# A change to a kernel

A Trainium2 kernel in raw Bass. Each change is traced through the code before it is run; then its result is given, and at the end why.

## The inputs

The reference program's inputs, by name, type and shape:

~~~text
L0_attn_x: float32 [2, 2048, 256]
L0_attn_Wq: float32 [256, 512]
L0_attn_Wk: float32 [256, 512]
L0_attn_Wv: float32 [256, 256]
L0_attn_Wg: float32 [256, 256]
L0_attn_Wgk1: float32 [256, 16]
L0_attn_Wgk2: float32 [16, 512]
L0_attn_bgk2: float32 [512]
L0_attn_Wo: float32 [256, 256]
L0_attn_gnw: float32 [64]
L0_ffn_Win: float32 [256, 64]
L0_ffn_bin_: float32 [64]
L0_ffn_W1: float32 [64, 16]
L0_ffn_b1: float32 [64, 16]
L0_ffn_W2: float32 [64, 16]
L0_ffn_b2: float32 [64]
L0_ffn_Wout: float32 [64, 256]
L0_ffn_bout: float32 [256]
L0_c: float32 [2, 256]
L0_wmod: float32 [256, 1536]
L1_attn_in_proj_w: float32 [1024, 256]
L1_attn_conv_w: float32 [512, 1, 4]
L1_attn_conv_b: float32 [512]
L1_attn_x_proj_w: float32 [96, 512]
L1_attn_dt_head_w: float32 [512, 64]
L1_attn_dt_head_b: float32 [512]
L1_attn_out_proj_w: float32 [256, 512]
L1_attn_D: float32 [512]
L1_ffn_gate_w: float32 [8, 256]
L1_ffn_w1: float32 [8, 256, 1024]
L1_ffn_w2: float32 [8, 1024, 256]
L1_c: float32 [2, 256]
L1_wmod: float32 [256, 1536]
~~~

## The kernel

This version passes the check below. Parts that the changes do not touch are left out, as marked.

~~~python
from collections import namedtuple
from contextlib import ExitStack
import itertools
import numpy as np
import concourse.bass as bass
from concourse import mybir
F32 = mybir.dt.float32
BF16 = mybir.dt.bfloat16
U32 = mybir.dt.uint32
I32 = mybir.dt.int32
F32R = mybir.dt.float32r
ALU = mybir.AluOpType
ACT = mybir.ActivationFunctionType
AX_X = mybir.AxisListType.X
P = 128
B, T, D = 2, 2048, 256
DC = D // P
TB = 256
NB = B * T // TB
BPB = T // TB
NT = TB // P
H, DK, DV, LR = 4, 128, 64, 16
CH = 64
NCH = TB // CH
GN = 16.0
FM, FI = 64, 16
FJ = FI // 2
DI, DS, DR, DCV = 512, 16, 64, 4
DT = DI // P
E, F = 8, 1024
K = 2 * T // E
NL = B * E
TT = T // P
LB = E * TT
LT = B * LB
SL = K // P
FT = F // P
BITS = 30
LOOKS = BITS // 2
SUMS = LOOKS + 4
PARTS = 5
WQ = 2 * DC * F // K
EPS = 1e-5
XBUF = 4
LRQ = 32
KV_SCALE = 2.0 ** -12
SLOTS = 8
STEPS = 64
AT = dict(
# ... lines 50 to 59 left out
PER_BLOCK = dict(
# ... lines 61 to 74 left out
def shape_constants():
# ... lines 76 to 84 left out
    c["causal"] = np.tile(causal * 1.0, (1, 4))
# ... lines 86 to 88 left out
    c["iota"] = np.tile(i, (P, 1))
# ... lines 90 to 93 left out
    c["bitsf"] = np.tile(bits.reshape(-1), (P, 1))
    return {k: np.ascontiguousarray(v, dtype=np.float32) for k, v in c.items()}
def layout(sizes):
    at, off = {}, 0
    for name, w in sizes:
        at[name] = (off, w)
        off += w
    return at, off
FIXED_SIZES = [("ident", P), ("ones", P), ("headones", P), ("upto", P), ("causal", 4 * CH), ("row64", 1)]
CONST_SIZES = FIXED_SIZES + [("samelist", P), ("segbefore", P), ("iota", P),
               ("token", 2 * NL * TT), ("bitsf", 3 * (BITS // 2))]
WEIGHT_SIZES = [("wq", DC * H * DK), ("wk", DC * H * DK), ("wv", DC * H * DV), ("wg", DC * H * DV),
# ... lines 106 to 109 left out
FOLD_SIZES = [("c0", DC * B), ("c1", DC * B), ("wo", DC * D), ("wout2", D), ("bout", D), ("outproj", DT * D)]
CONST_AT, CONST_W = layout(CONST_SIZES)
FIXED_W = layout(FIXED_SIZES)[1]
WEIGHT_AT, WEIGHT_W = layout(WEIGHT_SIZES)
FOLD_AT, FOLD_W = layout(FOLD_SIZES)
SEL_TILES = [("samelist", P, F32), ("segbefore", P, F32), ("iota", P, F32), ("token", 2 * LT, F32), ("bitsf", 3 * LOOKS, F32),
# ... lines 116 to 121 left out
SEL_AT, SEL_W = layout([(name, n) for name, n, _ in SEL_TILES])
EARLY_CONSTS = SEL_AT["prob"][0]
NEAR = 2 * TT
BANK_AT, _ = layout([("sums", P), ("bitsu", 3 * LOOKS), ("step", 1), ("one", 1), ("red", TT), ("a", P), ("b", P)])
class Selection:
    def __init__(self, nc, sem, home, scores, ones_s, ident_s):
        self.nc, self.sem, self.scores, self.ones_s, self.ident_s = nc, sem, scores, ones_s, ident_s
        self.steps_done = 0
        def tile(name, dt):
            a, n = SEL_AT[name]
            whole = home[:, a:a + n]
            return whole if dt == F32 else whole.bitcast(dt)
# ... lines 134 to 148 left out
    def scores_of(self, b):
        return self.scores[:, b * LB:(b + 1) * LB]
    def act_exp(self, act, b):
        act.wait_ge(self.sem("const2_in"), 16)
        act.wait_ge(self.sem("centred"), b + 1)
        at = slice(b * LB, (b + 1) * LB)
        act.activation(self.value[:, 0:2, at], self.token[:, :, at], ACT.Copy)
        act.activation(self.prob, self.scores_of(b), ACT.Exp).then_inc(self.sem("prob_exp"), 1)
    def pe_step(self, pe, b, n, bank):
        sem, cnt = self.sem, self.cnt
        pe.wait_ge(sem("selected"), b * SUMS + n)
        if n == 1:
            last = pe.transpose(bank[:, 0:P], self.pl[:, b * LB:(b + 1) * LB], self.ident_s)
        elif n <= LOOKS + 1:
            last = pe.matmul(bank[:, 0:3], self.samelist, cnt[:, :], start=True, stop=True)
# ... lines 164 to 168 left out
        else:
            last = pe.transpose(bank[:, 0:P], self.run, self.ident_s)
        last.then_inc(sem("sel_sums"), 1)
    def dve_step(self, dve, b, n, bank):
        sem, seg, thr, cand, cnt = self.sem, self.seg, self.thr, self.cand, self.cnt
        above, equal, marked = (self.hit[:, j, :] for j in range(3))
        at = slice(b * LB, (b + 1) * LB)
        def scratch(name, dt=F32):
            a, w = BANK_AT[name]
            return bank[:, a:a + w] if dt == F32 else bank[:, a:a + w].bitcast(dt)
        bitsu, step, red = scratch("bitsu", U32), scratch("step", U32), scratch("red")
        def do(instruction):
            self.steps_done += 1
            instruction.then_inc(sem("sel_step"), 1)
            dve.wait_ge(sem("sel_step"), self.steps_done)
        def look(i):
            do(dve.tensor_tensor(cand, thr.broadcast_to([P, 3]), bitsu[:, i * 3:i * 3 + 3], ALU.bitwise_or))
            for j in range(3):
                last = dve.tensor_scalar(self.hit[:, j, :], seg, cand[:, j:j + 1].bitcast(F32), 0.0, ALU.is_ge,
                                         ALU.add, accum_out=cnt[:, j:j + 1])
            last.then_inc(sem("selected"), 1)
        def settle(i):
            do(dve.tensor_scalar(self.passed, bank[:, 0:3], float(K), self.bitsf[:, i * 3:i * 3 + 1], ALU.is_ge, ALU.mult))
            with self.nc.allow_low_precision(reason="at most 3 at two bits: exact"):
                do(dve.tensor_reduce(step, self.passed, AX_X, ALU.add))
            do(dve.tensor_tensor(thr, thr, step, ALU.bitwise_or))
        def value_part(n):
            part, value = scratch("a"), self.value[:, :, at]
            if n < 3:
                do(dve.tensor_copy(value[:, 2 + n, :], part))
            if n < 2:
                do(dve.tensor_tensor(part, part, value[:, 2 + n, :], ALU.subtract))
# ... lines 201 to 260 left out
    def near(self, bank):
        a, w = BANK_AT["b"]
        return bank[:, 0:NEAR], bank[:, a:a + w].rearrange("p (n c) -> p n c", c=SL)
    def place(self, dve, k, bank=None):
        if k >= 2:
            dve.wait_ge(self.sem("slot_mm"), k - 1)
        at = slice(k * TT, (k + 1) * TT)
        lo, quarter = (self.lo, self.quarter) if bank is None else self.near(bank)
        dve.tensor_tensor(
            self.entries[:, k % 2],
            self.value[:, :, at].rearrange("p a t -> p t a").unsqueeze(3).broadcast_to([P, TT, PARTS, SL]),
            quarter[:, at, :].unsqueeze(2).broadcast_to([P, TT, PARTS, SL]), ALU.mult)
        dve.tensor_tensor(self.onehot[:, k % 2], self.iota.unsqueeze(1).broadcast_to([P, TT, P]),
                          lo[:, at].unsqueeze(2).broadcast_to([P, TT, P]), ALU.is_equal)\
            .then_inc(self.sem("onehot"), 1)
    def pe_slots(self, pe, k, bank):
        pe.wait_ge(self.sem("onehot"), k + 1)
        if k >= 1:
            pe.wait_ge(self.sem("ids"), k)
        for t in range(TT):
            last = pe.matmul(bank[:, 0:PARTS * SL], self.onehot[:, k % 2, t, :], self.entries[:, k % 2, t],
                             start=(t == 0), stop=(t == TT - 1))
        last.then_inc(self.sem("slot_mm"), 1)
    def slots(self, dve, k, bank):
        sums = bank[:, 0:PARTS * SL].rearrange("p (a c) -> p c a", c=SL)
        dve.wait_ge(self.sem("slot_mm"), k + 1)
        with self.nc.allow_low_precision(reason="whole numbers below 2 ** 24: exact"):
            dve.tensor_reduce(self.ids[:, k * SL:(k + 1) * SL], sums[:, :, 0:2], AX_X, ALU.add)
        dve.tensor_reduce(self.gates[:, k * SL:(k + 1) * SL], sums[:, :, 2:PARTS], AX_X, ALU.add)\
            .then_inc(self.sem("ids"), 1)
    def gather(self, pool, k, xg, xn_d):
        pool.wait_ge(self.sem("ids"), k + 1)
        for s in range(SL):
            pool.indirect_dma_start(
                xg[:, k % 2, s, :], None, xn_d[0:(k // E + 1) * T, :],
                bass.IndirectOffsetOnAxis(ap=self.ids[:, k * SL + s:k * SL + s + 1], axis=0))\
                .then_inc(self.sem(f"rows_in{k % 2}"), 16)
def load_half(sp, sem, k, n, w_in, w_ds):
    name, w_d = w_ds[n]
    if k >= 1:
        sp.wait_ge(sem("w_split"), (k - 1) * WQ + (n + 1) * WQ // 2)
    sp.dma_start(w_in[:, n * DC * F:(n + 1) * DC * F].rearrange("p (c f) -> p c f", c=w_d.shape[1] // P),
                 w_d[k % E:k % E + 1].rearrange("e (c p) f -> p (e c) f", p=P)).then_inc(sem(name), 16)
def build(nc, x_in, consts, weights, folds, wmod0, wmod1, w1_d, w2_d, out):
    xn_d = nc.dram_tensor("xn_rows", (B * T, D), F32, kind="Internal").ap()
    x_rows = x_in.rearrange("b t d -> (b t) d")
    out_rows = out.rearrange("b t d -> (b t) d")
    with ExitStack() as top:
        def keep(name, shape, dt=F32):
            return top.enter_context(nc.sbuf_tensor(name, shape, dt))
        names = {}
        def sem(name):
            if name not in names:
                names[name] = top.enter_context(nc.semaphore(name))
            return names[name]
        scores = keep("scores", [P, B * TT * E])
        fixed = keep("fixed", [P, FIXED_W])
        ident_s, ones_s = (fixed[:, CONST_AT[n][0]:CONST_AT[n][0] + P] for n in ("ident", "ones"))
        col1 = keep("col1", [P, 6 * DC * B])
        gb1 = keep("gb1", [P, B * D])
        W = keep("W", [P, WEIGHT_W])
        w_in = keep("w_in", [P, 2 * DC * F])
        xg = keep("xg", [P, 2, SL, D])
        select = Selection(nc, sem, W, scores, ones_s, ident_s)
        w_ds = (("w1_in", w1_d), ("w2_in", w2_d))
        with nc.Block() as block:
            last = layers(nc, block, sem, x_rows, consts, weights, folds, wmod0, wmod1, out_rows, xn_d,
                          scores, fixed, ones_s, ident_s, col1, gb1, W, w_in, xg, select, w_ds)
            experts(nc, block, sem, select, last, w_ds, w_in, xg, out_rows, xn_d, ident_s, col1, gb1)
LastTurns = namedtuple("LastTurns", "sp pe act dve pool")
def layers(nc, block, sem, x_rows, consts, weights, folds, wmod0, wmod1, out_rows, xn_d,
           scores, fixed, ones_s, ident_s, col1, gb1, W, w_in, xg, select, w_ds):
    with ExitStack() as ctx:
        def sb(name, shape, dt=F32):
            return ctx.enter_context(nc.sbuf_tensor(name, shape, dt))
        def ps(name, shape, dt=F32):
            return ctx.enter_context(nc.psum_tensor(name, shape, dt))
        def w(name):
            a, n = WEIGHT_AT[name]
            return W[:, a:a + n]
        def cols(name, n):
            return w(name).rearrange("p (c n) -> p c n", n=n)
        def fx(name):
            a, n = CONST_AT[name]
            return fixed[:, a:a + n]
# ... lines 346 to 361 left out
        def modcol(col, what, c, b):
            return col[:, bass.ds((what * DC + c) * B + b, 1)]
        kq_d = nc.dram_tensor("kq_rows", (2, 2 * DS, TB), F32, kind="Internal").ap()
# ... lines 365 to 382 left out
        S = sb("S", [P, 2 + NCH, H * DV])
# ... lines 384 to 399 left out
        ROOM = [("st", 4 * DT * TB), ("sq", 2 * DT * TB), ("kqb", SLOTS * 2 * TB), ("decT", 2 * NT * DI), ("ndT", 2 * NT * DI),
                ("u", 2 * DT * TB)]
        EARLY = [("wmod", 2 * DC * 6 * D), ("fold", FOLD_W), ("silr", 2 * B * DC * P), ("gabs", 4 * B * D), ("gsig", 4 * B * D),
# ... lines 403 to 405 left out
        def part(at, name):
            a, n = at[name]
            return room[:, a:a + n]
# ... lines 409 to 414 left out
        fold, wo_n = part(early_at, "fold"), part(early_at, "wo_n").rearrange("p (c n) -> p c n", c=DC)
        silr = part(early_at, "silr").rearrange("p (l b c n) -> p l b c n", l=2, b=B, c=DC)
        gabs, gsig = (part(early_at, name).rearrange("p (g n) -> p g n", g=4) for name in ("gabs", "gsig"))
        gmul = part(early_at, "gmul").rearrange("p (g n) -> p g n", g=3)
        bg = part(early_at, "bg").rearrange("p (b n) -> p b n", b=B)
        silc = sb("silc", [P, 2, DC * B])
        bpart = sb("bpart", [P, B, D], BF16)
        def fo(name):
            a, n = FOLD_AT[name]
            return fold[:, a:a + n]
# ... lines 425 to 431 left out
        pB = [ps(f"pB{i}", [P, 512]) for i in range(2)]
        pD = [ps(f"pD{i}", [P, 512]) for i in range(2)]
        pY = ps("pY", [P, NT, DI])
        def after(eng, name, value):
            if not (isinstance(value, int) and value <= 0):
                eng.wait_ge(sem(name), value)
        def upto(it):
            return min(it, NB) if isinstance(it, int) else it
        def batch(it):
            return (it - 1) // BPB
        def later(it):
            return ((it - 1) % BPB + BPB - 1) // BPB
        def x_at(it, t, n=1):
            return xt[:, bass.ds((it % XBUF) * (NT * D) + t * D, n * D)]
        def turn2(buf, it, n, at=0, size=None):
            return buf[:, bass.ds((it % 2) * n + at, size or n)]
        def flat(x):
            return x.rearrange("p a b -> p (a b)")
        def settled(eng):
            eng.wait_ge(sem("weights_in"), 16)
        def ln_stats(dve, it, n, src):
            for t in range(NT):
                i = dve.bn_stats(stat[n][:, t, :], src(t))
            i.then_inc(sem(f"ln{n}_stats"), 1)
            settled(dve)
            dve.wait_ge(sem(f"ln{n}_stats"), it * 2 + 1)
            for t in range(NT):
                i = dve.bn_aggr(mv[n][:, t, :], stat[n][:, t, :])
            i.then_inc(sem(f"ln{n}_stats"), 1)
        def ln_scale(act, it, n):
            act.wait_ge(sem(f"ln{n}_stats"), it * 2 + 2)
            act.activation(rstd[n][:, :], mv[n][:, :, 1], ACT.Ln, bias=epst[:, :]).then_inc(sem(f"ln{n}_rstd"), 1)
            act.activation(nm[n][:, :], mv[n][:, :, 0], ACT.Copy, scale=-1.0)
            act.wait_ge(sem(f"ln{n}_rstd"), it * 3 + 1)
            act.activation(rstd[n][:, :], rstd[n][:, :], ACT.Exp, scale=-0.5).then_inc(sem(f"ln{n}_rstd"), 1)
            act.wait_ge(sem(f"ln{n}_rstd"), it * 3 + 2)
            for t in range(NT):
                i = act.activation(nmr[n][:, t:t + 1], nm[n][:, t:t + 1], ACT.Copy, scale=rstd[n][:, t:t + 1])
            i.then_inc(sem(f"ln{n}_rstd"), 1)
        def ln_rows(act, it, n, src, dst):
            act.wait_ge(sem(f"ln{n}_rstd"), it * 3 + 3)
            for t in range(NT):
                i = act.activation(dst[:, t, :], src(t), ACT.Identity, bias=nmr[n][:, t:t + 1], scale=rstd[n][:, t:t + 1])
            i.then_inc(sem(f"ln{n}_rows"), 1)
        def turn(pe, it, n, rows, bank):
            pe.wait_ge(sem(f"ln{n}_rows"), it + 1)
            for c in range(DC):
                for t in range(NT):
                    i = pe.transpose(bank[:, c * TB + t * P:c * TB + (t + 1) * P], rows[:, t, c * P:(c + 1) * P],
                                     ident_s[:, :])
            i.then_inc(sem(f"turn_{n}"), 1)
        def modulate(act, it, n, bank, col, scale, shift, dst):
            act.wait_ge(sem(f"turn_{n}"), it + 1)
            if (it, n) == (1, "a"):
                act.wait_ge(sem("tail0"), 3)
            for c in range(DC):
                act.activation(dst[:, c, :], bank[:, c * TB:(c + 1) * TB], ACT.Identity,
                               bias=modcol(col, shift, c, batch(it)), scale=modcol(col, scale, c, batch(it)))\
                    .then_inc(sem(f"hT_{n}"), 1)
        def attn_pe(pe, it, n):
            def scores_of(hp):
                pe.wait_ge(sem("kin"), it * 2 + hp + 1)
                for t in range(NT):
                    for h2 in range(2):
                        i = pe.transpose(pA[1 - hp][:, (t * 2 + h2) * P:(t * 2 + h2 + 1) * P],
                                         kin[:, 2 * hp + h2, t * P:(t + 1) * P], ident_s[:, :])
                i.then_inc(sem("kgt_mm"), 1)
                for t, h2, c2 in itertools.product(range(NT), range(2), range(2)):
# ... lines 500 to 504 left out
            def added_of(hp):
                pe.wait_ge(sem("kgt"), it * 2 + hp + 1)
                for t in range(NT):
                    for h2 in range(2):
                        h = 2 * hp + h2
                        i = pe.matmul(pA[1 - hp][:, :].rearrange("p (c h n) -> p c h n", h=2, n=DV)[:, 2 * t:2 * t + 2, h2, :],
                                      kgt[:, t, h, :], vh[:, t, :, h * DV:(h + 1) * DV], start=True, stop=True)
                i.then_inc(sem("kv_mm"), 1)
            def summed_over(bank, hp):
                for h2 in range(2):
                    h = 2 * hp + h2
                    for t in range(NT):
                        i = pe.matmul(bank[:, h2 * TB + t * P:h2 * TB + (t + 1) * P],
                                      lz[:, (t * H + h) * DK:(t * H + h + 1) * DK], upto_s[:, :], start=True, stop=True)
                i.then_inc(sem("cum_mm"), 1)
# ... lines 520 to 580 left out
                def o_of(hp, c, h2):
                    return pA[0][h2 * DV:(h2 + 1) * DV, hp * TB + c * CH:hp * TB + (c + 1) * CH]
# ... lines 583 to 608 left out
        def project(pe, wt, bank, hp, done):
            for h2 in range(2):
                h = 2 * hp + h2
                for c in range(DC):
                    i = pe.matmul(bank[:, h2 * TB:(h2 + 1) * TB], wt[:, c, h * DK:(h + 1) * DK], hA[:, c, :],
                                  start=(c == 0), stop=(c == DC - 1))
            i.then_inc(sem(done), 1)
        def attn_act(act, it, n):
            def turned(hp):
                act.wait_ge(sem("kgt_mm"), it * 2 + hp + 1)
                act.activation(kgt[:, :, 2 * hp:2 * hp + 2, :],
                               pA[1 - hp][:, :].rearrange("p (t h n) -> p t h n", t=NT, h=2), ACT.Copy, scale=KV_SCALE)\
                    .then_inc(sem("kgt"), 1)
            def two(x, hp):
                return flat(x[:, 2 * hp:2 * hp + 2, :])
            def decays(hp):
                act.wait_ge(sem("cum_mm"), it * 2 + hp + 1)
                act.activation(two(qg, hp), pA[1 - hp][:, :], ACT.Exp, scale=1.0 / GN)
                act.activation(two(kin, hp), pA[1 - hp][:, :], ACT.Exp, scale=-1.0 / GN).then_inc(sem("eG"), 1)
# ... lines 628 to 648 left out
            if n == AT["abs"]:
                after(act, "og", it)
                for t in range(NT):
                    act.wait_ge(sem("z"), it * 2 + t + 1)
                    act.activation(lz[:, t * H * DK:(t + 1) * H * DK], pA[t][:, :], ACT.Abs).then_inc(sem("z_read"), 1)
            if n == AT["exl"]:
                act.wait_ge(sem("z_read"), it * 2 + 2)
# ... lines 656 to 686 left out
            def pair(x, hp):
                return x[:, 2 * hp:2 * hp + 2, :].rearrange("p h t -> p (h t)")
            def queries(hp):
                dve.wait_ge(sem("q_mm"), it * 2 + hp + 1)
                dve.scalar_tensor_tensor(pair(qg, hp), pA[1 - hp][:, :], DK ** -0.5, pair(qg, hp), ALU.mult, ALU.mult)\
                    .then_inc(sem("qg"), 1)
            def keys(hp):
                dve.wait_ge(sem("k_mm"), it * 2 + hp + 1)
                dve.tensor_tensor(pair(kin, hp), pA[0][:, :], pair(kin, hp), ALU.mult).then_inc(sem("kin"), 1)
# ... lines 696 to 711 left out
            def scored(hp):
                settled(dve)
                dve.wait_ge(sem(f"att_mm{hp}"), it + 1)
                dve.copy_predicated(att[:, :, 2 * hp:2 * hp + 2, :],
                                    causal[:, :].rearrange("p (t h n) -> p t h n", t=NT, h=2),
                                    pA[hp][:, 0:2 * NT * CH].rearrange("p (t h n) -> p t h n", t=NT, h=2))\
                    .then_inc(sem("att"), 1)
# ... lines 719 to 752 left out
        def front_pe(pe, it, n, back):
            def halves(out, kp, src):
                for k2 in range(2):
                    for t in range(NT):
                        i = pe.transpose(out[:, k2 * TB + t * P:k2 * TB + (t + 1) * P],
                                         src[:, t, (2 * kp + k2) * P:(2 * kp + k2 + 1) * P], ident_s[:, :])
                return i
            if n == AT["turn_b"]:
# ... lines 761 to 807 left out
            if n == AT["kturn"]:
                settled(pe)
                pe.wait_ge(sem("dkq"), it + 1)
                for t in range(NT):
                    i = pe.transpose(pB[0][:, t * 2 * DS:(t + 1) * 2 * DS], dkq[P - 2 * DS:, t * P:(t + 1) * P],
                                     ident_s[P - 2 * DS:, P - 2 * DS:])
                i.then_inc(sem("k_turn"), 1)
            for t in range(NT):
# ... lines 816 to 976 left out
        def nth(n, name, every):
            return (n - AT[name]) // every if (n - AT[name]) % every == 0 else -1
        def scan_pe(pe, it, n):
            half = nth(n, "dec", 2)
            if 0 <= half < 2 * DS:
# ... lines 982 to 985 left out
                for k2 in range(2):
                    for t in range(NT):
                        i = pe.transpose(pD[h][:, k2 * TB + t * P:k2 * TB + (t + 1) * P],
                                         decT[:, m % 2, t, (2 * h + k2) * P:(2 * h + k2 + 1) * P], ident_s[:, :])
                i.then_inc(sem("dec_mm"), 1)
            for t in range(NT):
                if n == AT[f"open{t}"]:
                    pe.wait_ge(sem("xs"), it * 2 + 2)
                    pe.wait_ge(sem("yz"), it * 2 - 1 + t)
                    for k in range(DT):
                        i = pe.matmul(pY[:, t, k * P:(k + 1) * P], xs[:, k, t * P:(t + 1) * P], dskip[:, k, :],
                                      start=(k == 0), stop=False, skip_group_check=True)
                    i.then_inc(sem("opened"), 1)
            piece = nth(n, "sum", 2)
            if 0 <= piece < 2 * DS:
# ... lines 1001 to 1003 left out
                for k in range(DT):
                    i = pe.matmul(pY[:, t, k * P:(k + 1) * P], sq[:, m % 2, k, t * P:(t + 1) * P], ident_s[:, :],
                                  start=False, stop=(m == DS - 1), is_transpose=True, skip_group_check=True)
                i.then_inc(sem("summed"), 1)
# ... lines 1008 to 1023 left out
        def scan_dve(dve, it, n):
            half = nth(n, "scan", 2)
            if 0 <= half < 2 * DS:
# ... lines 1027 to 1031 left out
                for k2 in range(2):
                    k = 2 * h + k2
                    run = st[:, m % 4, k, :]
                    dve.tensor_tensor_scan(run, pD[h][:, k2 * TB:(k2 + 1) * TB], run,
                                           last[:, bass.ds(later(it) * (DS * DT) + m * DT + k, 1)],
                                           ALU.mult, ALU.add).then_inc(sem("scanned"), 1)
# ... lines 1038 to 1055 left out
        def back_pe(pe, it, n, front):
            for kp in range(2):
                if n == AT[f"yt{kp}"]:
# ... lines 1059 to 1067 left out
                    for k2 in range(2):
                        for t in range(NT):
                            i = pe.transpose(pB[0][:, k2 * TB + t * P:k2 * TB + (t + 1) * P],
                                             tmpT[:, t, (2 * kp + k2) * P:(2 * kp + k2 + 1) * P], ident_s[:, :])
                    i.then_inc(sem("y_turn"), 1)
            if n == AT["out"]:
# ... lines 1074 to 1090 left out
            if n == AT["rows_d"]:
                act.wait_ge(sem("rows_out"), it * 16)
                act.wait_ge(sem("turn_d"), it)
                ln_rows(act, it, "d", lambda t: xo[:, t, :], xnC)
        def back_dve(dve, it, n):
            for t in range(NT):
                if n == AT[f"yz{t}"]:
                    dve.wait_ge(sem("summed"), it * 2 * DS + 2 * DS - 1 + t)
                    dve.wait_ge(sem("y_turn"), it * 2)
                    dve.tensor_tensor(tmpT[:, t, :], pY[:, t, :], turn2(szT, it, NT * DI, t * DI, DI), ALU.mult)\
                        .then_inc(sem("yz"), 1)
            if n == AT["x_scan"]:
                dve.wait_ge(sem("out_mm"), it + 1)
                dve.wait_ge(sem("x_out"), it * 16)
                dve.wait_ge(sem("lnd_rows"), it)
                dve.tensor_tensor(flat(xo[:, :, :]), x_at(it, 0, NT), pB[0][:, :], ALU.add).then_inc(sem("x_scan"), 1)
                settled(dve)
                dve.wait_ge(sem("x_scan"), it + 1)
                ln_stats(dve, it, "d", lambda t: xo[:, t, :])
        def gate_pe(pe, it, n, front):
            if n == AT["turn_d"]:
                if front is not None:
                    pe.wait_ge(sem("hT_b"), (front + 1) * DC)
                else:
                    pe.wait_ge(sem("u"), (NB + 1) * 2)
                turn(pe, it, "d", xnC, pB[0])
            if n == AT["score"]:
                pe.wait_ge(sem("hT_d"), (it + 1) * DC)
                for t in range(NT):
                    for c in range(DC):
                        i = pe.matmul(pB[0][:, t * E:(t + 1) * E], hD[:, c, t * P:(t + 1) * P], gate[:, c, :],
                                      start=(c == 0), stop=(c == DC - 1))
                i.then_inc(sem("score_mm"), 1)
        def gate_act(act, it, n):
            if n == AT["mod_d"]:
                act.wait_ge(sem("score_mm"), it)
                act.wait_ge(sem("turn_a"), upto(it + 4) + 1)
                modulate(act, it, "d", pB[0], col1, 4, 3, hD)
            if n == AT["scores"]:
                act.wait_ge(sem("score_mm"), it + 1)
                act.activation(scores[:, bass.ds((it - 1) * (NT * E), NT * E)], pB[0][:, 0:NT * E], ACT.Copy)\
                    .then_inc(sem("scores"), 1)
        MODS = ((0, 1), (3, 4))
        def mod_cols(pe, layer, whats):
            for what in whats:
                for m in (what * DC, what * DC + 1):
                    for c in range(DC):
                        i = pe.matmul(pD[0][:, layer * 6 * DC * B + m * B:layer * 6 * DC * B + (m + 1) * B],
                                      wmod[:, layer, c, m * P:(m + 1) * P], silc[:, layer, c * B:(c + 1) * B],
                                      start=(c == 0), stop=(c == DC - 1))
            return i
        MODS_AT, ROWS_AT, OUT_AT = (18, 24), (12, 18, STEPS + 5, STEPS + 20), STEPS + 30
        FOLDS_AT = (34, STEPS + 5, STEPS + 6, STEPS + 7, STEPS + 8)
        def early_pe(pe, n):
            if n == 10:
                pe.wait_ge(sem("wmod0_in"), 16)
                pe.wait_ge(sem("cols"), 1)
                mod_cols(pe, 0, MODS[1]).then_inc(sem("modcols"), 1)
            for half, at in enumerate(MODS_AT):
                if n == at:
                    if half == 0:
                        pe.wait_ge(sem("wmod1_in"), 16)
                        pe.wait_ge(sem("cols"), 2)
                    i = mod_cols(pe, 1, MODS[half])
                    if half == 1:
                        i.then_inc(sem("modcols"), 1)
            for g, at in enumerate(ROWS_AT):
                if n == at:
                    pe.wait_ge(sem("silr"), 2 * B * DC)
                    if g == 3:
                        pe.wait_ge(sem("grows"), 3)
                    layer, what = g // 2, 2 + g % 2 * 3
                    for b in range(B):
                        for c in range(DC):
                            i = pe.matmul((pY[:, 0], pY[:, 1], pD[1], pY[:, 0])[g][:, b * D:(b + 1) * D], silr[:, layer, b, c, :],
                                          wmod[:, layer, c, what * D:(what + 1) * D], start=(c == 0), stop=(c == DC - 1))
                    i.then_inc(sem("rows"), 1)
        def early_act(act, n):
            for g, at in enumerate(ROWS_AT):
                if n == at + 2:
                    act.wait_ge(sem("rows"), g + 1)
                    act.activation(gabs[:, g, :], (pY[:, 0], pY[:, 1], pD[1], pY[:, 0])[g][:, 0:B * D], ACT.Abs)\
                        .then_inc(sem("gabs"), 1)
        def mod_read(dve, n, layer, whats):
            dve.wait_ge(sem("modcols"), n)
            col = (col0, col1)[layer]
            a, b = whats[0] * DC * B, (whats[-1] + 1) * DC * B
            dve.tensor_copy(col[:, a:b], pD[0][:, layer * 6 * DC * B + a:layer * 6 * DC * B + b]).then_inc(sem("cols"), 1)
        def early_dve(dve, n):
            def plus_one(col, what):
                at = col[:, what * DC * B:(what + 1) * DC * B]
                dve.tensor_scalar(at, at, 1.0, None, ALU.add)
            if n == 2:
                mod_read(dve, 1, 0, MODS[0])
                dve.wait_ge(sem("cols"), 1)
                at = col0[:, DC * B:2 * DC * B]
                dve.tensor_scalar(at, at, 1.0, None, ALU.add).then_inc(sem("tail0"), 1)
            if n == 4:
                dve.wait_ge(sem("fixed_in"), 16)
                dve.tensor_copy(causal[:, :], fx("causal"))
                dve.wait_ge(sem("silc"), 2)
                for layer in range(2):
                    for b in range(B):
                        for c in range(DC):
                            dve.tensor_scalar(silr[:, layer, b, c, :], fx("ones"), silc[:, layer, c * B + b:c * B + b + 1],
                                              None, ALU.mult).then_inc(sem("silr"), 1)
            if n == 12:
                mod_read(dve, 2, 0, MODS[1])
                dve.wait_ge(sem("cols"), 2)
                plus_one(col0, 4)
            if n == MODS_AT[1] + 2:
                mod_read(dve, 3, 1, MODS[0])
                mod_read(dve, 3, 1, MODS[1])
                dve.wait_ge(sem("cols"), 4)
                plus_one(col1, 1)
                plus_one(col1, 4)
            for g, at in enumerate(ROWS_AT):
                if n == at + 4:
                    dve.wait_ge(sem("gabs"), g + 1)
                    dve.tensor_scalar(gsig[:, g, :], (pY[:, 0], pY[:, 1], pD[1], pY[:, 0])[g][:, 0:B * D], 0.0, 2.0, ALU.is_ge,
                                      ALU.mult).then_inc(sem("grows"), 1)
                    dve.tensor_scalar(gabs[:, g, :], gabs[:, g, :], 0.25, None, ALU.max).then_inc(sem("grows"), 1)
                    dve.wait_ge(sem("grows"), 3 * g + 2)
                    to = gmul[:, g, :] if g < 3 else gb1[:, :]
                    dve.scalar_tensor_tensor(to, gsig[:, g, :], -1.0, gabs[:, g, :], ALU.add, ALU.mult)\
                        .then_inc(sem("grows"), 1)
            if n == FOLDS_AT[0]:
                dve.wait_ge(sem("fold_in"), 16)
                dve.wait_ge(sem("weights2_in"), 16)
                dve.tensor_scalar(wo_n[:, :, :].rearrange("p c n -> p (c n)"), fo("wo"), w("gnw"), None, ALU.mult)\
                    .then_inc(sem("folded"), 1)
                dve.wait_ge(sem("folded"), 1)
                dve.wait_ge(sem("grows"), 6)
                for b in range(B):
                    ga0, gb0 = (gmul[:, g, b * D:(b + 1) * D] for g in range(2))
                    for c in range(DC):
                        dve.tensor_tensor(wo_g[:, b, c, :], wo_n[:, c, :], ga0, ALU.mult)
                    dve.tensor_tensor(wout_g[:, b, :], fo("wout2"), gb0, ALU.mult)
                    dve.tensor_tensor(bg[:, b, :], fo("bout"), gb0, ALU.mult).then_inc(sem("folded"), 1)
            for part, at in enumerate(FOLDS_AT[1:4]):
                if n == at:
                    dve.wait_ge(sem("folded"), 1 + B + 2 * part)
                    dve.tensor_copy(bpart[:, :, :], bg[:, :, :]).then_inc(sem("folded"), 1)
                    dve.wait_ge(sem("folded"), 1 + B + 2 * part + 1)
                    row = slice(32 * part, 32 * part + 1)
                    for t in range(NT):
                        dve.tensor_copy(bout_g[row, :, t, :], bpart[row, :, :])
                    dve.tensor_tensor(bg[:, :, :], bg[:, :, :], bpart[:, :, :], ALU.subtract).then_inc(sem("folded"), 1)
            if n == FOLDS_AT[4]:
                dve.scalar_tensor_tensor(b1s[:, :], w("w1"), w("bin"), w("b1"), ALU.mult, ALU.add).then_inc(sem("tail0"), 1)
                for k in range(DT):
                    dve.tensor_scalar(dskip[:, k, :], fx("ident"), w("dskip")[:, k:k + 1], None, ALU.mult)
            if n == OUT_AT:
                dve.wait_ge(sem("grows"), 9)
                for b in range(B):
                    for k in range(DT):
                        i = dve.tensor_tensor(oproj_g[:, b, k, :], fo("outproj")[:, k * D:(k + 1) * D],
                                              gmul[:, 2, b * D:(b + 1) * D], ALU.mult)
                i.then_inc(sem("early"), 1)
        STEPS_AT = [(NB - 1, n) for n in (17, 27, 29, 36, 52, 57, 63)]
        STEPS_AT += [(NB, n) for n in (5, 9, 14, 22, 30, 35, 38, 45, 52, 56, 58, 62)]
        STEPS_AT += [(NB + 1, n) for n in (0, 3)]
        PLACES_AT = [(NB + 1, 13), (NB + 1, 13)]
        TURNS_AT = [(NB + 1, 13), (NB + 1, 22)]
        READS_AT = [(NB + 1, 13), (NB + 1, 25)]
        def choose_dve(dve, i, n):
            for step, at in enumerate(STEPS_AT):
                if (i, n) == at:
                    select.dve_step(dve, 0, step, pA[0])
            for k in range(2):
                if (i, n) == PLACES_AT[k]:
                    select.place(dve, k, pA[0])
                if (i, n) == READS_AT[k]:
                    select.slots(dve, k, pA[1])
        def choose_pe(pe, i, n):
            for step, (turn_at, at) in enumerate(STEPS_AT[1:]):
                if (i, n) == ((turn_at, at - 1) if at else (turn_at - 1, STEPS - 1)) and 1 <= step <= SUMS:
                    select.pe_step(pe, 0, step, pA[0])
            for k in range(2):
                if (i, n) == TURNS_AT[k]:
                    select.pe_slots(pe, k, pA[1])
        def blocks_of(i, stages):
            return [i + d if s in stages else None for s, d in (("A", 2), ("F", 1), ("S", 0), ("C", -1), ("G", -2))]
        def turn_pe(pe, i, stages, steps=range(STEPS)):
            a, f, s, c, g = blocks_of(i, stages)
            if i == 0:
                pe.wait_ge(sem("weights2_in"), 16)
            if i == 1:
                pe.wait_ge(sem("early"), 1)
            for n in steps:
                if i < 1:
                    early_pe(pe, n + (i + 1) * STEPS)
                for it, m in ((c, n + STEPS), (s, n), (f, n - STEPS)):
                    if it is not None:
                        scan_pe(pe, it, m)
                for it, m in ((s, n + STEPS), (f, n)):
                    if it is not None:
                        front_pe(pe, it, m, c)
                if c is not None:
                    back_pe(pe, c, n, f)
                if g is not None:
                    gate_pe(pe, g, n + STEPS, f)
                for it, m in ((f, n + STEPS), (a, n)):
                    if it is not None:
                        attn_pe(pe, it, m)
                choose_pe(pe, i, n)
        def turn_act(act, i, stages, steps=range(STEPS)):
            a, f, s, c, g = blocks_of(i, stages)
            if i == 0:
                act.wait_ge(sem("weights2_in"), 16)
            if i == 1:
                act.wait_ge(sem("early"), 1)
            for n in steps:
                if i < 1:
                    early_act(act, n + (i + 1) * STEPS)
                for it, m in ((c, n + STEPS), (s, n), (f, n - STEPS)):
                    if it is not None:
                        scan_act(act, it, m)
                for it, m in ((s, n + STEPS), (f, n)):
                    if it is not None:
                        front_act(act, it, m)
                if c is not None:
                    back_act(act, c, n, f)
                if g is not None:
                    gate_act(act, g, n + STEPS)
                for it, m in ((f, n + STEPS), (a, n)):
                    if it is not None:
                        attn_act(act, it, m)
                if (i, n) == (NB - 1, STEPS_AT[0][1] + 4):
                    select.act_exp(act, 0)
        def turn_dve(dve, i, stages, steps=range(STEPS)):
            a, f, s, c, g = blocks_of(i, stages)
            for n in steps:
                if i < 1:
                    early_dve(dve, n + (i + 1) * STEPS)
                for it, m in ((c, n + STEPS), (s, n), (f, n - STEPS)):
                    if it is not None:
                        scan_dve(dve, it, m)
                for it, m in ((s, n + STEPS), (f, n)):
                    if it is not None:
                        front_dve(dve, it, m, c)
                if c is not None:
                    back_dve(dve, c, n)
                for it, m in ((f, n + STEPS), (a, n)):
                    if it is not None:
                        attn_dve(dve, it, m)
                choose_dve(dve, i, n)
        def turn_pool(pool, i, stages, steps=range(STEPS)):
            a, f, s, c, g = blocks_of(i, stages)
            for n in steps:
                for it, m in ((c, n + STEPS), (s, n), (f, n - STEPS)):
                    if it is not None:
                        scan_pool(pool, it, m)
        def turn_sp(sp, i, stages):
            a, f, s, c, g = blocks_of(i, stages)
            def load(it):
                sp.dma_start(x_at(it, 0, NT).rearrange("p (t n) -> p t n", n=D),
                             x_rows[bass.ds((it - 1) * TB, TB), :].rearrange("(t p) n -> p t n", p=P))\
                    .then_inc(sem("x_in"), 16)
            def spread(it, n):
                sp.wait_ge(sem("read_out"), it * DS + n + 1 - SLOTS + 1)
                pair = kq_d[bass.ds(it % 2, 1)].rearrange("o r t -> o (r t)")[:, 2 * n * TB:2 * (n + 2) * TB]
                sp.dma_start(kqb[:, n % SLOTS:n % SLOTS + 2].rearrange("p n w t -> p (n w t)"),
                             pair.broadcast_to([P, 4 * TB]))\
                    .then_inc(sem(f"kq_in{n % SLOTS // 2}"), 16)
# ... lines 1356 to 1401 left out
        def pipeline(eng, a_turn):
            a_turn(eng, -1, "A")
            a_turn(eng, 0, "AF")
            a_turn(eng, 1, "AFS")
            a_turn(eng, 2, "AFSC")
            for i in range(3, NB - 2):
                a_turn(eng, i, "AFSCG")
            a_turn(eng, NB - 2, "AFSCG")
            a_turn(eng, NB - 1, "FSCG")
            a_turn(eng, NB, "SCG")
        @block.sync
        def _(sp):
            sp.dma_start(fold[:, 0:2 * DC * B], folds[:, 0:2 * DC * B]).then_inc(sem("c_in"), 16)
            sp.dma_start(x_at(1, 0, NT).rearrange("p (t n) -> p t n", n=D),
                         x_rows[0:TB, :].rearrange("(t p) n -> p t n", p=P)).then_inc(sem("x_in"), 16)
            sp.dma_start(wmod[:, 0, :, 0:2 * D], wmod0.rearrange("(c p) n -> p c n", p=P)[:, :, 0:2 * D])\
                .then_inc(sem("mod0_in"), 16)
            pipeline(sp, turn_sp)
        @block.tensor
        def _(pe):
            pe.wait_ge(sem("silc"), 2)
            pe.wait_ge(sem("mod0_in"), 16)
            mod_cols(pe, 0, MODS[0]).then_inc(sem("modcols"), 1)
            pe.wait_ge(sem("fixed_in"), 16)
            pipeline(pe, turn_pe)
        @block.scalar
        def _(act):
            act.wait_ge(sem("c_in"), 16)
            for n in range(2):
                act.activation(silc[:, n, :], fo(f"c{n}"), ACT.Silu).then_inc(sem("silc"), 1)
            act.preload_act_table_set("natural_log_exp_and_others")
            act.wait_ge(sem("tail0"), 2)
            pipeline(act, turn_act)
        @block.vector
        def _(dve):
            dve.memset(epst[:, :], EPS)
            dve.memset(ones_b[:, :], 1.0)
            dve.memset(bout_g[:, :, :, :], 0.0)
            dve.memset(lr[:, :], 1.0)
            dve.memset(att[:, :, :, :], 0.0)
            dve.memset(vh[:, :, :, :], 0.0)
            dve.memset(S[:, 0, :], 0.0)
            dve.memset(tail[:, 0:DT * (DCV - 1)], 0.0).then_inc(sem("tail0"), 1)
            dve.memset(last[:, 0:DS * DT], 0.0).then_inc(sem("tail0"), 1)
            pipeline(dve, turn_dve)
        @block.gpsimd
        def _(pool):
            for name, n in PER_BLOCK.items():
                pool.sem_inc(sem(name), n)
            pipeline(pool, turn_pool)
        return LastTurns(turn_sp, turn_pe, turn_act, turn_dve, turn_pool)
def experts(nc, block, sem, select, last, w_ds, w_in, xg, out_rows, xn_d, ident_s, col1, gb1):
    with ExitStack() as ctx:
        def sb(name, shape, dt=F32):
            return ctx.enter_context(nc.sbuf_tensor(name, shape, dt))
        def ps(name, shape, dt=F32):
            return ctx.enter_context(nc.psum_tensor(name, shape, dt))
        def weights_of(name):
            return sb(name, [P, DC * F], F32R)
        def still_used(n):
            sb(f"layers_{n}", [P, n])
# ... lines 1463 to 1480 left out
        FIRST, PER_LIST = WQ + DC, FT + DC + WQ
        h = DC * F // 4
        def piece(slot, q):
            n, at = q // 4, slice((q % 4) * h, (q % 4 + 1) * h)
            return w_in[:, n * DC * F + (q % 4) * h:n * DC * F + (q % 4 + 1) * h], w_up[slot][n][:, at], w_rest[slot][n][:, at]
        IN_LIST = {(1 + n // 4, n % 4): n for n in range(SUMS + 2)}
        YZ, YT, PUTS = AT["yz1"], AT["yt1"], 5
        LN = AT["ln_d"]
        TURN, SCORE = range(0, AT["turn_d"] - STEPS + 2), range(AT["turn_d"] - STEPS + 2, STEPS)
        @block.sync
        def _(sp):
            for half in range(2):
                load_half(sp, sem, 1, half, w_in, w_ds)
            last.sp(sp, NB + 1, "CG")
            for k in range(2, NL):
                for half in range(2):
                    load_half(sp, sem, k, half, w_in, w_ds)
        @block.vector
        def _(dve):
            def split(whole, upper, rest, done, count):
                dve.wait_ge(sem("upper"), count)
                dve.tensor_tensor(rest, whole, upper.bitcast(F32), ALU.subtract).then_inc(sem(done), 1)
            def split_weights(k, q, count):
                whole, upper, rest = piece(k % 2, q)
                split(whole, upper, rest, "w_split", count)
            def select_step(n):
                if n is not None:
                    select.dve_step(dve, 1, n, pc[:, 0, :])
# ... lines 1509 to 1511 left out
            for c in range(DC):
                split(hg[:, c, :], hg_up[:, c, :], hg_rest[:, c, :], "hg_split", WQ // 2 + c + 1)
            last.dve(dve, NB + 1, "CG", range(YZ + 1, STEPS))
            for k in range(NL):
                done = FIRST + k * PER_LIST
                for f in range(FT):
# ... lines 1518 to 1523 left out
                    if f == 1:
                        select_step(IN_LIST.get((k, 0)))
                    if f == (FT - 1 if k == 0 else 3) and k + 2 < NL:
                        select.place(dve, k + 2)
                    if f == 5:
                        select_step(IN_LIST.get((k, 1)))
                def split_rows():
                    for c in range(DC):
                        split(hg[:, c, :], hg_up[:, c, :], hg_rest[:, c, :], "hg_split", done + FT + c + 1)
                if 1 <= k < NL - 1:
                    split_rows()
                for s in range(SL):
# ... lines 1536 to 1546 left out
                    if s == 0:
                        select_step(IN_LIST.get((k, 2)))
                    if s == (2 if k == 0 else 1) and k + 2 < NL:
                        select.slots(dve, k + 2, pc[:, 1, :])
                    if s == 2:
                        select_step(IN_LIST.get((k, 3)))
        @block.scalar
        def _(act):
            def put(to, whole):
                act.activation(to, whole, ACT.Copy).then_inc(sem("upper"), 1)
            def put_weights(k, half):
                for q in range(half * WQ // 2, (half + 1) * WQ // 2):
                    put_piece(k, q)
            def put_piece(k, q):
                if q % (WQ // 2) == 0:
                    act.wait_ge(sem(w_ds[q * 2 // WQ][0]), (k + 1) * 16)
                whole, upper, _ = piece(k % 2, q)
                put(upper, whole)
            def rows_of(k):
                for c in range(DC):
                    act.wait_ge(sem("gt_mm"), k * DC + c + 1)
                    sc, sh = ((what * DC + c) * B + k // E for what in (4, 3))
                    act.activation(hg[:, c, :], pt[:, c, :], ACT.Identity, bias=col1[:, sh:sh + 1],
                                   scale=col1[:, sc:sc + 1]).then_inc(sem("hg"), 1)
                for c in range(DC):
                    act.wait_ge(sem("hg"), k * DC + c + 1)
                    put(hg_up[:, c, :], hg[:, c, :])
# ... lines 1574 to 1579 left out
            for k in range(NL):
# ... lines 1581 to 1595 left out
                if k == 0:
                    act.preload_act_table_set("natural_log_exp_and_others")
                    last.act(act, NB + 1, "CG", range(LN, STEPS))
                if k == 1:
                    select.act_exp(act, 1)
# ... lines 1601 to 1609 left out
        def _(pe):
            def turned(k):
                pe.wait_ge(sem(f"rows_in{k % 2}"), (k // 2 + 1) * SL * 16)
                for c in range(DC):
                    for s in range(SL):
                        m = pe.transpose(pt[:, c, s * P:(s + 1) * P], xg[:, k % 2, s, c * P:(c + 1) * P], ident_s)
                    m.then_inc(sem("gt_mm"), 1)
            upper, rest = (lambda x, y: x), (lambda x, y: y)
            def in_parts(to, chunks, stationary, moving, before=None):
                for c in range(chunks):
                    if before is not None:
                        before(c)
                    for n, (p0, p1) in enumerate(((upper, upper), (upper, rest), (rest, upper))):
                        m = pe.matmul(to, stationary(c, p0), moving(c, p1),
                                      start=(c == 0 and n == 0), stop=(c == chunks - 1 and n == 2))
                return m
            def select_step(n):
                if n is not None and 1 <= n <= SUMS:
                    select.pe_step(pe, 1, n, pc[:, 0, :])
            last.pe(pe, NB + 1, "CG", range(0, YT + 1))
            turned(0)
            last.pe(pe, NB + 1, "CG", range(YT + 1, STEPS))
            for k in range(NL):
                pe.wait_ge(sem("hg_split"), (k + 1) * DC)
                pe.wait_ge(sem("w_split"), k * WQ + WQ // 2)
                for f in range(FT):
# ... lines 1636 to 1641 left out
                    if f == 1:
                        select_step(IN_LIST.get((k - 1, 3)))
                    if f == 4:
                        select_step(IN_LIST.get((k, 0)))
                if k + 1 < NL:
                    turned(k + 1)
                pe.wait_ge(sem("w_split"), (k + 1) * WQ)
                def hidden_chunk(f):
                    pe.wait_ge(sem("h1_split"), k * FT + f + 1)
                for s in range(SL):
# ... lines 1652 to 1662 left out
                    if s == 0:
                        select_step(IN_LIST.get((k, 1)))
                    if s == 2:
                        select_step(IN_LIST.get((k, 2)))
        @block.gpsimd
        def _(pool):
            def scatter(k):
                if k % E == 0:
                    pool.wait_ge(sem("x_out"), ((k // E + 1) * BPB + 1) * 16)
                for s in range(SL):
                    pool.wait_ge(sem("scaled"), k * SL + s + 1)
                    pool.indirect_dma_start(
                        out_rows, bass.IndirectOffsetOnAxis(ap=select.ids[:, k * SL + s:k * SL + s + 1], axis=0),
                        ys[:, k % 2, s, :], None, compute_op=ALU.add).then_inc(sem(f"added{k % 2}"), 16)
# ... lines 1677 to 1693 left out
def rows_of_chunks(a):
    n = a.shape[1]
    c = -(-a.shape[0] // P)
    full = np.zeros((c * P, n), np.float32)
    full[:a.shape[0]] = a
    return full.reshape(c, P, n).transpose(1, 0, 2).reshape(P, c * n)
def kernel(**inputs):
# ... lines 1701 to 1705 left out
    def spaced(x):
        gap = np.zeros((x.shape[0], P - x.shape[1]), np.float32)
        return np.concatenate([x[:, :DR], gap, x[:, DR:]], axis=1)
    def per_tile(x):
        gap = np.zeros((LRQ - x.shape[0], x.shape[1]), np.float32)
        return np.concatenate([x, gap] * NT, axis=0)
    def pair(x):
        return np.concatenate([x[:, 0::2], x[:, 1::2]], axis=0)
# ... lines 1714 to 1728 left out
    fd = {
        "wo": rows_of_chunks(a["L0_attn_Wo"]),
        "wout2": np.concatenate([a["L0_ffn_Wout"], a["L0_ffn_Wout"]], axis=0),
        "bout": np.tile(a["L0_ffn_bout"][None, :], (P, 1)),
# ... lines 1733 to 1743 left out
    args = [nc.dram_tensor(n, v.shape, mybir.dt.from_np(v.dtype), kind="ExternalInput").ap() for n, v in arrays.items()]
    args.append(nc.dram_tensor("y_out", (B, T, D), F32, kind="ExternalOutput").ap())
# ... lines 1746 to 1749 left out
~~~

## The check

Each version is built for the chip and then run in the instruction-level simulator with its race detector on. The run must end, and the outputs must be finite and agree with the reference within bounds. A version can fail by a data race, a semaphore race, a deadlock, NaN or inf, wrong values, a read of memory that it has not written, or a refusal by the build. The simulator fills memory that was never written with NaN and refuses most reads of bytes that still belong to an earlier tile.

## Change 1, to the kernel above

~~~diff
--- before.py
+++ after.py
@@ -1141,6 +1141,10 @@
             return i
         MODS_AT, ROWS_AT, OUT_AT = (18, 24), (12, 18, STEPS + 5, STEPS + 20), STEPS + 30
         FOLDS_AT = (34, STEPS + 5, STEPS + 6, STEPS + 7, STEPS + 8)
+        FILLERS = {24: 10, 33: 4, 48: 18, 58: 6, 60: 5, 62: 16, STEPS + 6: 12, STEPS + 8: 4, STEPS + 21: 30, STEPS + 34: 6, STEPS + 35: 6, STEPS + 52: 6, STEPS + 58: 6, STEPS + 62: 16}
+        def filler(pe, n):
+            for _ in range(FILLERS.get(n, 0)):
+                pe.transpose(pD[0][:, 2 * P:3 * P], ident_s[:, :], ident_s[:, :])
         def early_pe(pe, n):
             if n == 10:
                 pe.wait_ge(sem("wmod0_in"), 16)
@@ -1294,6 +1298,8 @@
                     if it is not None:
                         attn_pe(pe, it, m)
                 choose_pe(pe, i, n)
+                if i < 1:
+                    filler(pe, n + (i + 1) * STEPS)
         def turn_act(act, i, stages, steps=range(STEPS)):
             a, f, s, c, g = blocks_of(i, stages)
             if i == 0:
~~~

### Trace

1. Hunks.
- Hunk 1 adds `FILLERS` and `filler(pe, n)`. Each filler is a PE transpose of `ident_s` into `pD[0][:, 2 * P:3 * P]`, columns 256..383 of PSUM tensor `pD[0]`. No wait, no increment.
- Hunk 2 calls `filler(pe, n + (i + 1) * STEPS)` at the end of every PE step of turns i = -1 and i = 0.

2. Schedule. Turn -1 gives indices 0..63, with fillers at 24, 33, 48, 58, 60, 62. Turn 0 gives 64..127, with fillers at 70, 72, 85, 98, 99, 116, 122, 126, which are steps 6, 8, 21, 34, 35, 52, 58, 62.

3. Operands. Both inputs are fp32 SBUF [128,128]; the output is fp32 PSUM [128,128], 512 bytes per partition. `pD[0]` is [P, 512] fp32, 2 KiB, one bank, so the output fits. `ident_s` is read after `pe.wait_ge(sem("fixed_in"), 16)`, which precedes `pipeline(pe, turn_pe)`. No new allocation.

4. Other users of `pD[0]`: `mod_cols` (PE writes), `mod_read` (DVE reads), `scan_pe` (writes) and `scan_dve` (reads). `mod_cols` writes column `layer * 24 + m * B`; the largest is layer 1, m = 9, columns 42..43. These bytes are disjoint from 256..383, but the bank is the same and both cover all 128 partitions.

5. Do fillers break an accumulation group? The `mod_cols` groups open and close within one call (`start=(c == 0), stop=(c == DC - 1)`), and the fillers follow the call. The Trainium skill, PSUM — Partial Sum Buffer, states that a first matmul clears written-bits and leaves data. The columns keep their values.

6. DVE reads before step 24. `mod_read(dve, 1, 0, MODS[0])` at n = 2 raises `cols` to 1; `mod_read(dve, 2, 0, MODS[1])` at n = 12 raises it to 2. PE at n = 18 runs `pe.wait_ge(sem("cols"), 2)`. Both reads are complete before any filler.

7. DVE reads at step 26. PE at n = 24, half 1, runs `mod_cols(pe, 1, MODS[1])` and `i.then_inc(sem("modcols"), 1)`, so `modcols` becomes 3. DVE at `MODS_AT[1] + 2` = 26 runs `dve.wait_ge(sem("modcols"), n)` with n = 3 and copies `pD[0][:, 24:32]`, then `pD[0][:, 36:44]`. With the change, ten fillers follow at the end of PE step 24, after any attention instructions of that step. Does anything order them against these two copies?
- Fillers before the copies: the `modcols` increment sits on the last `mod_cols` matmul, ahead of the fillers, so it does not cover them.
- Copies before the fillers: a PE wait on something DVE raises at its step 26 or later would give this. The printed PE waits on `cols` ask for 1 and 2 only, and the copies raise it to 3 and 4. `early_pe` has no other wait at n = 24.
The same increment releases DVE and leaves PE free to write the bank. That PSUM page states that a TensorE write and a VectorE read on one bank and quadrant collide even at disjoint columns, and that guarding must go by bank, not by address. The printed lines leave this pair unordered.

8. Unseen lines. `attn_pe` at step 24 and the `AT` table are left out, so waits there cannot be read. The printed lines hold no PE wait at step 24 on DVE work of step 26.

9. Fillers at 33 and later against the same copies. No printed PE wait asks `cols` for 4. Order could come through attention semaphores raised by DVE after step 26, such as `kin`; their steps are left out. Open, and later than step 7.

10. Scan in turn 0. `blocks_of(0, "AF")` gives f = 1, and `scan_pe(pe, 1, n - STEPS)` runs with m from -64 to -1. It writes `pD[h]` only if `AT["dec"]` lets `half` reach 0 at a negative m. For h = 0, k2 = 1, t = 0 the output is columns 256..383, the filler's own bytes, and `scan_dve` reads `pD[0][:, 256:512]`. If this starts in turn 0, the late fillers at 122 and 126 would overwrite or race with decays. `AT` is left out, so this stays undecided.

11. Semaphores. The fillers neither wait nor increment, so every count is unchanged and no cycle or ambiguous wait arises. Nothing printed reads a filler's result as unwritten data.

12. Weighing. The first fault met is in turn -1: the ten fillers of step 24 write the bank of `pD[0]` with no order against the two `mod_read` copies of step 26. A pass needs a detector that tracks only bytes there and no scan overlap in turn 0. The forecast is a PSUM bank conflict reported as a data race.

Verdict before the run: it fails with a data race (chance of passing: 27 in 100).

### Result

The version failed with a data race.

~~~text
PsumBankConflict: PSUM bank conflict (core 0): DVE READ(pD0) and the earlier PE WRITE(pD0) both use PSUM bank 4, partitions 0-31, and nothing orders them: the earlier instruction is PE instruction #64 and engine DVE is only synchronized with PE instructions through #54.
Prior Instruction I-573 :  PE Matmult out=[dt.float32@pD0_set+256:[[512, 128], [1, 128]]] in=[dt.float32@fixed_set:[[769, 128], [1, 128]], dt.float32@fixed_set:[[769, 128], [1, 128]]] start_tensor_calc=True stop_tensor_calc=True is_transpose=True tile_size=(128, 128) tile_position=(0, 0) 
Current Instruction I-13792 : DVE TensorCopy wait:S[modcols]>=3 out=[dt.float32@col1_set:[[24, 128], [1, 8]]] in=[dt.float32@pD0_set+24:[[512, 128], [1, 8]]]  update:S[cols]++1
~~~

## Trying a fix

Step 7 found this fault: PE instruction #64 is a filler into `pD0_set+256`, and I-13792 is the `pD0_set+24` copy released by `modcols` >= 3, which synchronizes DVE only through #54. Steps 9 and 10 left cases open for later fillers, which the patch covers too.

~~~diff
--- before.py
+++ after.py
@@ -1142,7 +1142,10 @@
         MODS_AT, ROWS_AT, OUT_AT = (18, 24), (12, 18, STEPS + 5, STEPS + 20), STEPS + 30
         FOLDS_AT = (34, STEPS + 5, STEPS + 6, STEPS + 7, STEPS + 8)
-        FILLERS = {24: 10, 33: 4, 48: 18, 58: 6, 60: 5, 62: 16, STEPS + 6: 12, STEPS + 8: 4, STEPS + 21: 30, STEPS + 34: 6, STEPS + 35: 6, STEPS + 52: 6, STEPS + 58: 6, STEPS + 62: 16}
+        FILLERS = {23: 10, 33: 4, 48: 18, 58: 6, 60: 5, 62: 16, STEPS + 6: 12, STEPS + 8: 4, STEPS + 21: 30, STEPS + 34: 6, STEPS + 35: 6, STEPS + 52: 6, STEPS + 58: 6, STEPS + 62: 16}
         def filler(pe, n):
-            for _ in range(FILLERS.get(n, 0)):
+            if n == 33:
+                pe.wait_ge(sem("cols"), 4)
+            before_scan = 2 * STEPS + AT["dec"] - 1
+            for _ in range(sum(count for at, count in FILLERS.items() if min(at, before_scan) == n)):
                 pe.transpose(pD[0][:, 2 * P:3 * P], ident_s[:, :], ident_s[:, :])
         def early_pe(pe, n):
~~~

At step 23 the ten fillers follow the `cols` >= 2 wait and precede the `modcols` increment that releases the copies. Later fillers follow `cols` >= 4, and the clamp keeps them ahead of the first `dec` transpose. The new wait needs only DVE step 26 by PE step 33, so a deadlock is unlikely. The main risk is another reader of `pD[0]` in left-out lines. Chance of passing: 80 in 100.

The patched version passed the check.

The run confirms that this patch passes, though the patched version was not run on a chip. It cures the reported fault, since the ten fillers now precede the releasing increment. They leave step 24 for step 23. Keeping them later, behind a wait for `cols` at 4, was another place. The clamp takes its bound from `AT["dec"]`, whose value is left out, so whether it moves any filler cannot be read here. The move, the wait and the clamp were not tested apart.

## Why change 1 failed

The rule is in the message and in the Trainium skill, PSUM — Partial Sum Buffer: two engines on one bank and quadrant collide even at disjoint columns, so guarding goes by bank and quadrant. In the original kernel no printed PE write to `pD[0]` follows the `modcols` increment of step 24 within turn -1, so that increment covered every printed one up to the end of that turn; the writes of `scan_pe` come in later turns. A chip would be harmed when the two overlap: that page reports an error status and mostly wrong data for colliding reads, here the values in `col1`.

The trace in hindsight. Step 7 decided it. Step 8 rested on left-out lines; the message settles that no hidden wait orders the pair. It also settles step 12's doubt: the detector tracks banks, not only bytes. Steps 9 and 10 stay unsettled for the failing version, since its message reports only one pair. The patched version passed with a wait and a clamp added for them, which does not show that either was needed.

To carry over. When adding PE instructions that write PSUM, even if nobody reads their output, list every ScalarE or VectorE access to that bank in the 32-partition quadrants written, not only to those columns. Check that each is ordered against the new writes; an increment on an earlier matmul does not cover instructions issued after it.
